# Sequence block with complex-decay convolution, MLP and top-2 mixture of experts

A Trainium2 kernel in raw Bass, and a series of changes to it. Each change is traced through the code, then its result is given.

The kernel takes eight batches of 1024 tokens through normalisation, a decaying rotation run as two scans, a hidden layer with Silu, and a router that picks two of eight experts per token. The batches overlap in a software pipeline: the Pool, scalar, tensor and vector engines each run their own `iteration(i)` and hold steps of several batches at once, with work slots, `h_hi`, `rows` and the PSUM banks reused from batch to batch. Pool scatters each token's row into a DRAM region for its expert pair. In the tail, tiles of 128 sorted rows are loaded, multiplied by the two experts whose offsets are packed in `table`, and stored by token number. Only counting semaphores order the engines, and most waits name a count worked out from a batch or tile number.

## The inputs

The reference program's inputs, by name, type and shape:

~~~text
L0_attn_x: float32 [8, 1024, 128]
L0_attn_ln_gamma: float32 [128]
L0_attn_ln_beta: float32 [128]
L0_attn_phazor_re: float32 [128]
L0_attn_phazor_im: float32 [128]
L0_attn_phazor_init_re: float32 [128]
L0_attn_phazor_init_im: float32 [128]
L0_attn_last_conv_re: float32 [128]
L0_attn_last_conv_im: float32 [128]
L0_attn_w1: float32 [128, 512]
L0_attn_b1: float32 [512]
L0_attn_w2: float32 [512, 128]
L0_attn_b2: float32 [128]
L0_ffn_router_w: float32 [8, 128]
L0_ffn_w1: float32 [8, 256, 128]
L0_ffn_b1: float32 [8, 256]
L0_ffn_w2: float32 [8, 128, 256]
L0_ffn_b2: float32 [8, 128]
~~~

## The kernel

This version passes the check below. Parts that the changes do not touch are left out, as marked.

~~~python
import concourse.bass as bass
from concourse import mybir
from contextlib import ExitStack
BATCHES, LENGTH, D = 8, 1024, 128
FF = 512
EXPERTS, EF = 8, 256
TILE = 128
TPB = LENGTH // TILE
TOKENS = BATCHES * LENGTH
HALF = 512
FC = FF // 128
EC = EF // 128
EPS = 1e-5
(GAMMA, BETA, P_RE, P_IM, INIT_RE, INIT_IM, LAST_RE, LAST_IM) = range(8)
B1 = 8
MB1 = B1 + FC
MB2 = MB1 + EXPERTS * EC
COLS = MB2 + EXPERTS
EXP_HALVINGS = 7
EXP_DEGREE = 10
EXP_LARGEST = 104.0
LARGE = 3.0e38
STEP = 32
POWERS = 10
SPARE = 8
PAIRS = [(a, b) for a in range(EXPERTS) for b in range(a + 1, EXPERTS)]
NP = len(PAIRS)
ROW = 272
REGION = TOKENS + TILE
ZERO_ROW = NP * REGION
PACK = 11
GROUP = 4
NOWHERE = 2 * ZERO_ROW
R_RES, R_PA, R_PB, R_ID = D, 2 * D, 2 * D + 1, 2 * D + 2
EARLY_BATCHES = 7
EARLY = (EARLY_BATCHES * LENGTH - NP * (TILE - 1)) // TILE
TILES = (TOKENS + NP * (TILE - 1)) // TILE
SKIPPED = 1 << 16
ROWBUFS = 3
INS = 8
OUTS = 4
RING = 4
def block_moe_kernel(nc, x, cols, w1, w2, b2, router, mw1, mw2, out):
    f32 = mybir.dt.float32
    f32r = mybir.dt.float32r
    bf16 = mybir.dt.bfloat16
    i32 = mybir.dt.int32
    u32 = mybir.dt.uint32
    ALU = mybir.AluOpType
    ACT = mybir.ActivationFunctionType
    AX = mybir.AxisListType.X
# ... lines 52 to 54 left out
    with ctx, nc.allow_low_precision(reason="counts of at most 64 are whole in bf16"):
        def sb(name, shape, dt=f32):
            return ctx.enter_context(nc.sbuf_tensor(name, shape, dt))
        def sem(name):
            return ctx.enter_context(nc.semaphore(name))
# ... lines 60 to 74 left out
        work = sb("work", [128, 18, LENGTH])
        def slot(k):
            return work[:, k, :]
        def tiled(ap):
# ... lines 79 to 83 left out
        silu = [slot(11), slot(12)]
        xm_t = slot(14)
        w1_sb, w1_g = work[:, 15, 0:FF], work[:, 15, FF:2 * FF]
        mw1_sb = work[:, 16:18, :].rearrange("p a b -> p (a b)")
        diag = work[:, 9:11, :].rearrange("p a b -> p (a b)")
        diag2 = slot(11)
        ring = [mw1_sb[:, k * 2 * EF:(k + 1) * 2 * EF] for k in range(RING)]
        b2_rows, b2_lo = work[0:2, 12, 0:HALF], work[0:2, 12, HALF:LENGTH]
        b2_hi = h_hi[0:2, 0:HALF]
        b2_first = work[0:2, 13, 0:HALF]
        rows = [sb(f"rows{q}", [128, TPB, ROW]) for q in range(ROWBUFS)]
        mag = sb("mag", [128, 7])
        abs_p, decay_factor = mag[:, 3:4], mag[:, 6:7]
# ... lines 97 to 182 left out
        valid = sb("valid", [NP, 1])
        valid_b = sb("valid_b", [NP, 128])
        beyond = sb("beyond", [128, TILES])
        mask = sb("mask", [128, TILES], u32)
        table = sb("table", [128, TILES], i32)
        tin = [sb(f"tin{k}", [128, ROW]) for k in range(INS)]
        xt = [sb(f"xt{q}", [128, 128]) for q in range(2)]
        hid_t = [sb(f"hid_t{q}", [128, 2 * EF]) for q in range(2)]
        biased = [sb(f"biased{q}", [128, D]) for q in range(2)]
        result = [sb(f"result{k}", [128, D]) for k in range(OUTS)]
        out_id = [sb(f"out_id{k}", [128, 1], u32) for k in range(OUTS)]
        sorted_dram = nc.dram_tensor("sorted_rows", (NP * REGION + TILE, ROW), f32, kind="Internal").ap()
        def bank(name, k=1):
            return ctx.enter_context(nc.psum_tensor(name, [128, k * HALF], f32))
        turn_p = bank("turn_p", 2)
        up_p = [bank(f"up_p{k}") for k in range(3)]
        route_p = bank("route_p")
        down_p = bank("down_p", 2)
        logit_p = route_p[:, 0:TPB * EXPERTS].rearrange("p (t e) -> p t e", e=EXPERTS)
        place_p = route_p[:, TPB * EXPERTS:TPB * (EXPERTS + NP)].rearrange("p (t e) -> p t e", e=NP)
        mid_p = up_p[0:2]
        y_p, xt_p = [down_p[:, 0:2 * D], up_p[2][:, 0:2 * D]], down_p[:, HALF:HALF + TILE]
        count_p, sum_p = turn_p[0:NP, HALF:HALF + 1], turn_p[0:NP, HALF + 1:HALF + 2]
        fact_p = turn_p[:, HALF + 128:HALF + 128 + TILES]
        valid_p = turn_p[:, HALF + 256:HALF + 256 + TILES]
        s_par = sem("params_loaded")
        s_w = sem("weights_loaded")
        s_mw1 = sem("expert_up_weights_loaded")
# ... lines 211 to 290 left out
        LAST = BATCHES - 1
        def after(eng, semaphore, count):
            if count > 0:
                eng.wait_ge(semaphore, count)
# ... lines 295 to 304 left out
        def live(b):
            return 0 <= b <= LAST
        def live_tile(s):
            return 0 <= s < TILES
        def xm_of(b):
            return rows[b % ROWBUFS][:, :, 0:D]
        def x2_of(b):
            return rows[b % ROWBUFS][:, :, R_RES:R_RES + D]
        class Tail:
            logits = -1
            choose = 0
            tanh = 4
            place = 4
            positions = 5
            counts = 5
            sums = 6
            facts = 7
            sort = 6
            apart = 2
        def both_experts(packed):
            at = (EXPERTS - 1) * EF
            return packed & at, (packed >> PACK) & at
        def tile_range(stage):
            return (0, EARLY) if stage == 0 else (EARLY, TILES)
        @block.sync
        def _(sp):
# ... lines 331 to 343 left out
            for k in range(NP + 1):
                sp.dma_start(sorted_dram[k * REGION:k * REGION + TILE, :], zeros[:, :]).then_inc(s_zero, 16)
            def tile(s):
                if s == EARLY:
# ... lines 348 to 365 left out
            for k in range(OUTS):
                sp.wait_ge(s_put[k], 16 * len(range(k, TILES, OUTS)))
        @block.gpsimd
        def _(pool):
            g = nc.gpsimd
            made, ordered = [0], [0]
            def link(ins):
                made[0] += 1
                ins.then_inc(s_pc, 1)
                pool.wait_ge(s_pc, made[0])
            def then(ins):
                ins.then_inc(s_po, 1)
                ordered[0] += 1
                pool.wait_ge(s_po, ordered[0])
# ... lines 380 to 410 left out
            def sort_constants():
                g.memset(strict[:, :], 1.0)
                g.memset(ones_b[:, :], 1.0)
                g.memset(first_n[:, :], 0.0)
                for q in range(ROWBUFS):
                    g.memset(rows[q][:, :, R_ID + 1:], 0.0)
                g.iota(token[:, :], [[TILE, BATCHES * TPB]], base=0, channel_multiplier=1)
                g.iota(spill_i[:, :], [[TILE, NP]], base=TILE, channel_multiplier=0)
                g.iota(all_i[:, :], [[TOKENS, NP]], base=0, channel_multiplier=0)
                g.memset(zeros[:, :], 0.0).then_inc(s_zeros, 1)
                g.iota(thr_i[:, :], [[TILE, BATCHES * TPB]], base=TILE, channel_multiplier=0)
                g.iota(slot_i[:, :], [[1, TILES]], base=0, channel_multiplier=0)
                g.iota(row_i[:, :], [[TILE, TILES]], base=TILE, channel_multiplier=-1)
                g.iota(base_i[:, :], [[0, 1]], base=TILE - NOWHERE, channel_multiplier=REGION)
                link(g.iota(pair_i[:, :], [[0, 1]], base=0, channel_multiplier=1))
                link(g.affine_select(out=strict[:, :], in_=strict[:, :], compare_op=ALU.is_gt, fill=0.0, base=0,
                                     pattern=[[1, 128]], channel_multiplier=-1))
                g.tensor_copy(strict_b[:, :], strict[:, :])
                g.tensor_copy(region_b[:, 0, :], all_i[:, :])
                g.tensor_copy(region_b[:, 1, :], spill_i[:, :])
                g.tensor_copy(thr[:, :], thr_i[:, :])
                g.tensor_copy(slot_n[:, :], slot_i[:, :])
                g.tensor_scalar(first_n[0:1, :], slot_i[0:1, :], float(TILE), float(NOWHERE), ALU.mult, ALU.add)
                g.tensor_copy(row_n[:, :], row_i[:, :])
                g.tensor_copy(base_t[:, :], base_i[:, :])
                g.tensor_copy(pair_t[:, :], pair_i[:, :]).then_inc(s_const, 1)
            def x0_scales(b):
                pool.wait_ge(s_x0m, b + 1)
                after(pool, s_sc0, b)
                after(pool, s_hn, b - 1)
                after(pool, s_xn, b - 1)
                var = mom0[b % 2][:, :, 1]
                g.tensor_tensor(var_eps[:, 0, :], var, eps[:, :], ALU.add)
                g.tensor_tensor(tmp[:, 2, :], mom0[b % 2][:, :, 0], neg_one[:, :], ALU.mult)
                then(g.tensor_scalar(var_eps[:, 1, :], var, 1.0 + EPS, EPS * EPS, ALU.mult, ALU.add))
                then(g.tensor_tensor(scale0[b % 2][:, :, :].rearrange("p a b -> p (a b)"),
                                     var_eps[:, :, :].rearrange("p a b -> p (a b)"), neg_half[:, :], ALU.pow))
                g.tensor_tensor(shift0[b % 2][:, :, :], tmp[:, 2:3, :].to_broadcast([128, 2, TPB]), scale0[b % 2][:, :, :],
                                ALU.mult).then_inc(s_sc0, 1)
            def x1_scales(b):
                pool.wait_ge(s_x1m, b + 1)
                after(pool, s_h2, b)
                g.tensor_tensor(tmp[:, 0, :], mom1[:, :, 0], neg_one[:, :], ALU.mult)
                then(g.tensor_tensor(tmp[:, 1, :], mom1[:, :, 1], eps[:, :], ALU.add))
                then(g.tensor_tensor(scale1[:, :], tmp[:, 1, :], neg_half[:, 0:TPB], ALU.pow))
                g.tensor_tensor(shift1[:, :], tmp[:, 0, :], scale1[:, :], ALU.mult).then_inc(s_sc1, 1)
            def x2_scales(b):
                pool.wait_ge(s_x2m, b + 1)
                after(pool, s_xm, b)
                g.tensor_tensor(tmp[:, 6, :], mom2[:, :, 0], neg_one[:, :], ALU.mult)
                then(g.tensor_tensor(tmp[:, 7, :], mom2[:, :, 1], eps[:, :], ALU.add))
                then(g.tensor_tensor(scale2[:, :], tmp[:, 7, :], neg_half[:, 0:TPB], ALU.pow))
                g.tensor_tensor(shift2[:, :], tmp[:, 6, :], scale2[:, :], ALU.mult).then_inc(s_sc2, 1)
            def sort_rows(b, tiles):
                if tiles[0] == 0:
                    pool.wait_ge(s_pos, b + 1)
                    pool.wait_ge(s_prob, b + 1)
                    pool.wait_ge(s_xm, b + 1)
                for j in tiles:
                    g.indirect_dma_start(sorted_dram, bass.IndirectOffsetOnAxis(pos[b % 2][:, j:j + 1], 0),
                                         rows[b % ROWBUFS][:, j, :], None).then_inc(s_sort[b], 16)
            def iteration(i):
                b0, b1, b2, b3, chosen_b = i - 1, i + 1, i + 2, i + 3, i - 2
                if live(b1):
                    x1_scales(b1)
                if live(b0):
                    x2_scales(b0)
                if live(b3):
                    x0_scales(b3)
                if live(chosen_b):
                    sort_rows(chosen_b, range(TPB))
            decay()
            x0_scales(0)
            x0_scales(1)
            sort_constants()
            x1_scales(0)
            x0_scales(2)
            for i in range(LAST):
                iteration(i)
            x2_scales(LAST - 1)
            sort_rows(LAST - 2, range(TPB))
            sort_rows(LAST - 1, range(TPB))
            x2_scales(LAST)
            def store(s):
                pool.wait_ge(s_o, s + 1)
                k = s % OUTS
                g.indirect_dma_start(out_rows, bass.IndirectOffsetOnAxis(out_id[k][:, :], 0), result[k][:, :], None,
                                     bounds_check=TOKENS - 1, oob_is_err=False).then_inc(s_put[k], 16)
            for s in range(TILES):
                store(s)
# ... lines 501 to 504 left out
        def _(a):
            s_ = nc.scalar
            a.wait_ge(s_par, 16)
            def load_table(function, k):
                s_.activation(spare_a[:, k:k + 1], par[:, BETA:BETA + 1], function)
            load_table(ACT.Silu, 0)
            def silu_act(b, c):
                for h in range(2):
                    k = b * 2 * FC + 2 * c + h
                    a.wait_ge(s_up, k + 1)
                    after(a, s_dn, b * FC + (c - 1))
                    s_.activation(half(silu[c % 2], h), up_p[k % 3][:, :], ACT.Silu, bias=b1_all[:, c:c + 1])\
                        .then_inc(s_silu, 1)
            def conv_input(b):
                a.wait_ge(s_t1, b + 1)
                after(a, s_ui, b)
                s_.activation(u, turn_p[:, :], ACT.Identity, bias=par[:, BETA:BETA + 1],
                              scale=par[:, GAMMA:GAMMA + 1]).then_inc(s_u, 1)
            def x1_norm(b):
                a.wait_ge(s_sc1, b + 1)
                after(a, s_t3, b)
                for j in range(TPB):
                    last = s_.activation(h2[:, j, :], x1[b % 2][:, j, :], ACT.Identity, bias=shift1[:, j:j + 1],
                                         scale=scale1[:, j:j + 1])
                last.then_inc(s_h2, 1)
            def high(b):
                a.wait_ge(s_t3, b + 1)
                after(a, s_up, b * 2 * FC)
                s_.activation(h_hi[:, :], turn_p[:, :], ACT.Copy).then_inc(s_hi, 1)
            def x0_norm(b):
                a.wait_ge(s_sc0, b + 1)
                after(a, s_t1, b)
                for j in range(TPB):
                    last = s_.activation(hn[:, j, :], tile_of(resid, b, j), ACT.Identity,
                                         bias=shift0[b % 2][:, 1, j:j + 1], scale=scale0[b % 2][:, 1, j:j + 1])
                last.then_inc(s_hn, 1)
            def x0_plain_norm(b):
# ... lines 542 to 545 left out
                last.then_inc(s_xn, 1)
            def x2_norm(b):
                a.wait_ge(s_sc2, b + 1)
                for j in range(TPB):
                    last = s_.activation(xm_of(b)[:, j, :], x2_of(b)[:, j, :], ACT.Identity, bias=shift2[:, j:j + 1],
                                         scale=scale2[:, j:j + 1])
                last.then_inc(s_xm, 1)
            def xm_copy(b):
                a.wait_ge(s_t4, b + 1)
                after(a, s_rt, b)
                s_.activation(xm_t, turn_p[:, :], ACT.Copy).then_inc(s_xmt, 1)
            def probabilities(b):
                q = rows[b % ROWBUFS]
                a.wait_ge(s_gap, b + 1)
                s_.activation(th[:, :, :], gap[:, :, :], ACT.Tanh).then_inc(s_tanh, 1)
                a.wait_ge(s_tanh, b + 1)
                s_.activation(q[:, :, R_PA:R_PA + 1], th[:, :, :], ACT.Identity, bias=half_pow[:, 0:1], scale=0.5)
                s_.activation(q[:, :, R_PB:R_PB + 1], th[:, :, :], ACT.Identity, bias=half_pow[:, 0:1], scale=-0.5)\
                    .then_inc(s_prob, 1)
            def iteration(i):
                b0, b1, b2, b3, chosen_b = i - 1, i + 1, i + 2, i + 3, i - 2
                if live(i):
                    silu_act(i, 0)
                    silu_act(i, 1)
                if live(b2):
                    conv_input(b2)
                if live(b1):
                    x1_norm(b1)
                if live(i):
                    silu_act(i, 2)
                if live(chosen_b):
                    probabilities(chosen_b)
                if live(b0):
                    x2_norm(b0)
                    xm_copy(b0)
                if live(i):
                    silu_act(i, 3)
                if live(b1):
                    high(b1)
                if live(b2):
                    x0_plain_norm(b2)
                if live(b3):
                    x0_norm(b3)
# ... lines 589 to 598 left out
            def folded_copies():
                for k in range(4):
                    a.wait_ge(s_fold, k + 1)
                    s_.activation(half(mw1_c, k), (up_p + [route_p])[k][:, :], ACT.Copy).then_inc(s_folded, 1)
                for k in range(2):
                    a.wait_ge(s_fold, 4 + k + 1)
                    rows_of = b2_all[:, k * 4 * EF:(k + 1) * 4 * EF].rearrange("p (e f) -> p e f", f=EF)
                    s_.activation(rows_of[:, :, 0:D], up_p[k][:, :].rearrange("p (e d) -> p e d", d=D), ACT.Copy)\
                        .then_inc(s_folded, 1)
            a.wait_ge(s_w, 16 * 4)
            a.wait_ge(s_ident, 1)
            s_.activation(b2_hi, b2_rows, ACT.Copy).then_inc(s_aw, 1)
            s_.activation(w1_g, w1_sb, ACT.Copy, scale=par[:, GAMMA:GAMMA + 1]).then_inc(s_aw, 1)
            a.wait_ge(s_aw, 1)
            s_.activation(b2_first, b2_hi.bitcast(f32), ACT.Copy, scale=ident[0:2, 0:1])
            a.wait_ge(s_aw, 2)
            s_.activation(w1_hi[:, :], w1_g, ACT.Copy).then_inc(s_whi, 1)
            bias_diagonals()
            x0_norm(0)
            conv_input(0)
            a.wait_ge(s_ore, 1)
            s_.activation(in_re, out_re, ACT.Copy, scale=par[:, INIT_RE:INIT_RE + 1])
            s_.activation(vi, out_re, ACT.Copy, scale=par[:, INIT_IM:INIT_IM + 1]).then_inc(s_ire, 1)
            x0_norm(1)
            x0_plain_norm(0)
# ... lines 624 to 629 left out
            a.wait_ge(s_b1, 1)
            for i in range(0, LAST):
                iteration(i)
            silu_act(LAST, 0)
            silu_act(LAST, 1)
            x2_norm(LAST - 1)
            silu_act(LAST, 2)
            xm_copy(LAST - 1)
            silu_act(LAST, 3)
            probabilities(LAST - 2)
            a.wait_ge(s_prob, LAST - 1)
            probabilities(LAST - 1)
            load_table(ACT.Gelu, 1)
            def x_copy(s):
                a.wait_ge(s_xt, s + 1)
                after(a, s_mid, s - 1)
                s_.activation(xt[s % 2][:, :], xt_p, ACT.Identity, bias=one_col[:, :]).then_inc(s_xs, 1)
            def gelu(s):
                a.wait_ge(s_mid, s + 1)
                after(a, s_y, s - 1)
                s_.activation(hid_t[s % 2][:, :], mid_p[s % 2][:, :], ACT.Gelu).then_inc(s_gelu, 1)
            def weights(s):
                if s == 0:
                    a.wait_ge(s_table, 1)
                    a.wait_ge(s_folded, 4)
                if s == EARLY:
                    a.wait_ge(s_table, 2)
                if s % GROUP == 0:
                    n = min(GROUP, TILES - s)
                    a.load(packed_a[s // GROUP % 2][0:n], table[32:33, s:s + n])
                at = both_experts(a.snap(packed_a[s // GROUP % 2][s % GROUP]))
                after(a, s_mid, s - RING + 1)
                for k in range(2):
                    last = s_.activation(ring[s % RING][:, k * EF:(k + 1) * EF], mw1_c[:, bass.ds(at[k], EF)], ACT.Copy)
                last.then_inc(s_rw, 1)
            packed_a = [[a.alloc_register(f"packed_a{q}{k}") for k in range(GROUP)] for q in range(2)]
            for s in range(3):
                weights(s)
            x2_norm(LAST)
            xm_copy(LAST)
            for s in range(-3, TILES):
                if live_tile(s + 1):
                    gelu(s + 1)
                if live_tile(s + 3):
                    x_copy(s + 3)
                    if s >= 0:
                        weights(s + 3)
                if s == Tail.tanh:
                    probabilities(LAST)
        @block.tensor
        def _(pe):
            t = nc.tensor
            def turned(src, done):
# ... lines 683 to 685 left out
            def mlp_up(b, c):
# ... lines 687 to 689 left out
                for h in range(2):
# ... lines 691 to 694 left out
                    t.matmul(dst, w1_hi[:, k], half(h_hi, h), start=False, stop=False)
                    t.matmul(dst, w1_lo[:, k], half(h_hi, h), start=False, stop=True).then_inc(s_up, 1)
            def mlp_down(b, c):
                if c == 0:
# ... lines 699 to 710 left out
            def conv_turn(b):
                pe.wait_ge(s_conv, b + 1)
                if b == 0:
                    pe.wait_ge(s_u, 2)
                after(pe, s_lo, b)
                turned(lambda j: vi[:, j * TILE:(j + 1) * TILE], s_t2)
            def hn_turn(b):
                pe.wait_ge(s_hn, b + 1)
                if b == 1:
                    pe.wait_ge(s_u, 1)
                else:
                    after(pe, s_x1, b)
                turned(lambda j: hn[:, j, :], s_t1)
            def h2_turn(b):
                pe.wait_ge(s_h2, b + 1)
                if live(b + 1):
                    pe.wait_ge(s_u, b + 2)
                after(pe, s_xmt, b - 1)
                turned(lambda j: h2[:, j, :], s_t3)
# ... lines 730 to 774 left out
            def iteration(i):
                b0, b1, b2, chosen_b = i - 1, i + 1, i + 2, i - 2
                early = i == 0
                if early:
                    mlp_up(i, 0)
                if live(b1):
                    conv_turn(b1)
                if live(i):
                    if not early:
                        mlp_up(i, 0)
                    mlp_up(i, 1)
                if live(b2):
                    hn_turn(b2)
                if live(i):
                    mlp_down(i, 0)
                    mlp_up(i, 2)
                if live(chosen_b):
                    place(chosen_b)
                if live(i):
                    mlp_down(i, 1)
                if live(b0):
                    xm_turn(b0)
                if live(i):
                    mlp_up(i, 3)
                if live(b1):
                    h2_turn(b1)
                if live(i):
                    mlp_down(i, 2)
                if live(b0):
                    route(b0)
                if live(i):
                    mlp_down(i, 3)
# ... lines 807 to 816 left out
            for k in range(4):
                dst = (up_p + [route_p])[k][:, :]
                t.matmul(dst, centre_f[:, :], half(mw1_sb, k), start=True, stop=False)
                t.matmul(dst, mean_f[:, :], half(diag, k), start=False, stop=True).then_inc(s_fold, 1)
            hn_turn(1)
            for k in range(2):
                pe.wait_ge(s_folded, k + 1)
                t.matmul(up_p[k][:, :], ones_f[:, :], half(diag2, k), start=True, stop=True).then_inc(s_fold, 1)
            conv_turn(0)
            h2_turn(0)
            pe.wait_ge(s_wsplit, 1)
            pe.wait_ge(s_b1, 1)
            pe.wait_ge(s_folded, 6)
# ... lines 830 to 841 left out
            mlp_down(LAST, 3)
            place(LAST - 1)
            tile_counts(0)
            tile_sums(0)
            tile_facts(0)
            xm_turn(LAST)
            def tile_up(s):
                pe.wait_ge(s_xs, s + 1)
                pe.wait_ge(s_rw, s + 1)
                if s < 2:
                    pe.wait_ge(s_silu, BATCHES * 2 * FC)
                after(pe, s_gelu, s - 1)
                for c in range(2 * EC):
                    last = t.matmul(mid_p[s % 2][:, c * TILE:(c + 1) * TILE], ring[s % RING][:, c * 128:(c + 1) * 128],
                                    xt[s % 2][:, :], start=True, stop=True)
                last.then_inc(s_mid, 1)
            def tile_turn(s):
                pe.wait_ge(s_in[s % INS], 16 * (s // INS + 1))
                if s == 0:
                    pe.wait_ge(s_x2, BATCHES)
                after(pe, s_xs, s)
                t.transpose(xt_p, tin[s % INS][:, 0:D], ident[:, :]).then_inc(s_xt, 1)
            def tile_down(s, a_at, b_at):
                pe.wait_ge(s_gelu, s + 1)
                after(pe, s_o, s - 1)
                for c in range(2 * EC):
                    e = c // EC
                    at = (a_at, b_at)[e] + (c % EC) * D
                    last = t.matmul(y_p[s % 2][:, e * D:(e + 1) * D], hid_t[s % 2][:, c * 128:(c + 1) * 128],
                                    mw2_sb[:, bass.ds(at, D)], start=c % EC == 0, stop=c % EC == EC - 1,
                                    skip_group_check=True)
                last.then_inc(s_y, 1)
            def experts_of(s):
                if s == 0:
                    pe.wait_ge(s_table, 1)
                if s == EARLY:
                    pe.wait_ge(s_table, 2)
                if s % GROUP == 0:
                    n = min(GROUP, TILES - s)
                    pe.load(packed_pe[s // GROUP % 2][0:n], table[32:33, s:s + n])
                return both_experts(pe.snap(packed_pe[s // GROUP % 2][s % GROUP]))
            pe.wait_ge(s_mw2, 16)
            packed_pe = [[pe.alloc_register(f"packed_pe{q}{k}") for k in range(GROUP)] for q in range(2)]
            at = {}
            for s in range(-3, TILES):
                if live_tile(s + 1):
                    tile_up(s + 1)
                if live_tile(s + 3):
                    tile_turn(s + 3)
                if live_tile(s):
                    tile_down(s, *at.pop(s))
                if live_tile(s + 1):
                    at[s + 1] = experts_of(s + 1)
                if s == Tail.logits:
                    route(LAST)
                if s == Tail.place:
                    place(LAST)
                if s == Tail.counts:
                    tile_counts(1)
                if s == Tail.sums:
                    tile_sums(1)
# ... lines 903 to 905 left out
        def _(v):
            d = nc.vector
            made, taken, ordered, chose, tabled = [0], [0], [0], [0], [0]
            def link(ins, meanwhile=None):
                made[0] += 1
                ins.then_inc(s_vc, 1)
# ... lines 912 to 914 left out
            def mark(ins):
                ins.then_inc(s_vo, 1)
                ordered[0] += 1
                return ordered[0]
            def then(ins):
                v.wait_ge(s_vo, mark(ins))
            def chain(ins):
                ins.then_inc(s_tv, 1)
# ... lines 923 to 945 left out
            def x2_sum(b):
                v.wait_ge(s_dn, (b + 1) * FC)
                if live(b - ROWBUFS):
                    v.wait_ge(s_sort[b - ROWBUFS], 16 * TPB)
                d.tensor_tensor(x2_of(b), tiled(down_p[:, :]), batch_of(resid, b), ALU.add).then_inc(s_x2, 1)
            def x2_stats(b):
                v.wait_ge(s_x2, b + 1)
                after(v, s_sc2, b)
                moments(lambda j: x2_of(b)[:, j, :], stats2, mom2, s_x2m)
            def x1_sum(b):
                v.wait_ge(s_t2, b + 1)
                v.wait_ge(s_xn, b + 1)
                after(v, s_h2, b - 1)
                if b == 0:
                    v.wait_ge(s_fold, 4)
                d.tensor_tensor(x1[b % 2], xn, tiled(turn_p[:, :]), ALU.add).then_inc(s_x1, 1)
                v.wait_ge(s_x1, b + 1)
                after(v, s_sc1, b)
                moments(lambda j: x1[b % 2][:, j, :], stats1, mom1, s_x1m)
            def x_statistics(b):
                v.wait_ge(s_x, b * 16 + 16)
                after(v, s_x0m, b)
                return mark(statistics(lambda j: tile_of(resid, b, j), stats0))
            def x_moments(b, counted):
                v.wait_ge(s_vo, counted)
                after(v, s_sc0, b - 1)
                aggregates(stats0, mom0[b % 2], s_x0m)
            def rotate_re(b):
                v.wait_ge(s_u, b + 1)
                after(v, s_conv, b)
                return mark(d.tensor_tensor(vr, u, in_re, ALU.mult))
            def rotate_im(b):
                after(v, s_t2, b)
                d.tensor_tensor(vi, u, in_im, ALU.mult).then_inc(s_ui, 1)
            def scans(b, rotated):
                decay = decay_factor.to_broadcast([128, LENGTH])
                v.wait_ge(s_vo, rotated)
                then(d.tensor_tensor_scan(vr, decay, vr, start_v[:, 0:1], ALU.mult, ALU.add))
                v.wait_ge(s_ui, b + 1)
                d.tensor_tensor_scan(vi, decay, vi, start_v[:, 1:2], ALU.mult, ALU.add).then_inc(s_vi, 1)
                then(d.tensor_tensor(vr, vr, out_re, ALU.mult))
                v.wait_ge(s_vi, b + 1)
                d.tensor_tensor(vi, vi, out_im, ALU.mult).then_inc(s_ti, 1)
            def convolution(b):
                v.wait_ge(s_ti, b + 1)
                d.tensor_tensor(vi, vr, vi, ALU.subtract).then_inc(s_conv, 1)
            def low(b):
                v.wait_ge(s_hi, b + 1)
                d.tensor_tensor(h_lo[:, :], turn_p[:, :], h_hi[:, :].bitcast(f32), ALU.subtract).then_inc(s_lo, 1)
            def wide(ap, n=EXPERTS):
                return ap.to_broadcast([128, TPB, n])
            def choose_first(b):
                v.wait_ge(s_rt, b + 1)
                chain(d.tensor_reduce(best[:, :, :], logit_p, AX, ALU.max))
                chain(d.tensor_tensor(scored[:, :, :], logit_p, wide(best[:, :, :]), ALU.is_equal))
                chain(d.tensor_tensor(scored[:, :, :], scored[:, :, :], wide(order[:, :, :]), ALU.mult))
                chain(d.tensor_reduce(pick1[:, :, :], scored[:, :, :], AX, ALU.max))
            def choose_second(b):
                chain(d.tensor_tensor(first[:, :, :], scored[:, :, :], wide(pick1[:, :, :]), ALU.is_equal))
                chain(d.scalar_tensor_tensor(out=masked[:, :, :], in0=first[:, :, :], scalar=-LARGE, in1=logit_p,
                                             op0=ALU.mult, op1=ALU.add))
                chain(d.tensor_reduce(runner[:, :, :], masked[:, :, :], AX, ALU.max))
                chain(d.tensor_tensor(scored[:, :, :], masked[:, :, :], wide(runner[:, :, :]), ALU.is_equal))
                chain(d.tensor_tensor(scored[:, :, :], scored[:, :, :], wide(order[:, :, :]), ALU.mult))
                chain(d.tensor_reduce(pick2[:, :, :], scored[:, :, :], AX, ALU.max))
            def choose_pair(b):
                d.tensor_tensor(best[:, :, :], best[:, :, :], runner[:, :, :], ALU.subtract)
                d.tensor_tensor(first_low[:, :, :], pick1[:, :, :], pick2[:, :, :], ALU.is_gt)
                chain(d.tensor_tensor(code[:, :, :], pick1[:, :, :], pick2[:, :, :], ALU.add))
                after(v, s_tanh, b)
                d.scalar_tensor_tensor(out=gap[:, :, :], in0=first_low[:, :, :], scalar=-0.5, in1=best[:, :, :],
                                       op0=ALU.add, op1=ALU.mult).then_inc(s_gap, 1)
                chain(d.tensor_tensor(chosen[:, :, :], wide(code[:, :, :], NP), wide(pair_code[:, :, :], NP),
                                      ALU.is_equal))
                chain(d.tensor_reduce(in_batch[:, :], chosen[:, :, :].rearrange("p t e -> p e t"), AX, ALU.add))
                if b == 0:
                    d.tensor_copy(before[1][:, :], in_batch[:, :]).then_inc(s_chosen, 1)
                else:
                    d.tensor_tensor(before[(b + 1) % 2][:, :], before[b % 2][:, :], in_batch[:, :], ALU.add)\
                        .then_inc(s_chosen, 1)
            def choose(b, part=None):
                for k, step in enumerate((choose_first, choose_second, choose_pair)):
                    if part in (None, k):
                        step(b)
            def positions(b):
                v.wait_ge(s_place, b + 1)
                chain(d.tensor_tensor(placed[:, :, :], place_p, chosen[:, :, :], ALU.mult))
                d.tensor_copy(rows[b % ROWBUFS][:, :, R_ID:R_ID + 1].bitcast(u32), batch_of2(token, b))
                if live(b - 2):
                    v.wait_ge(s_sort[b - 2], 16 * TPB)
                d.tensor_reduce(pos[b % 2][:, :].unsqueeze(2), placed[:, :, :], AX, ALU.add).then_inc(s_pos, 1)
            def batch_of2(ap, b):
                return ap[:, b * TPB:(b + 1) * TPB].unsqueeze(2)
            def pair_facts():
                v.wait_ge(s_const, 1)
                chain_t(d.tensor_scalar(run_cmp[:, :], run_start[:, :], pair_t[:, :], None, ALU.is_le))
                d.tensor_reduce(ab_sum[:, 0:1], run_cmp[:, :], AX, ALU.add)
                chain_t(d.tensor_tensor(run_cmp[:, :], run_cmp[:, :], run_weight[:, :], ALU.mult))
                chain_t(d.tensor_reduce(ab_sum[:, 1:2], run_cmp[:, :], AX, ALU.add))
                chain_t(d.tensor_tensor(ab_sum[:, 1:2], ab_sum[:, 1:2], pair_t[:, :], ALU.add))
                chain_t(d.tensor_scalar(ab_sum[:, 1:2], ab_sum[:, 1:2], float(EF << PACK), float(EF << PACK),
                                        ALU.mult, ALU.add))
                d.scalar_tensor_tensor(out=facts[:, 32:33], in0=ab_sum[:, 0:1], scalar=float(EF), in1=ab_sum[:, 1:2],
                                       op0=ALU.mult, op1=ALU.add)
# ... lines 1050 to 1092 left out
            def iteration(i):
                b0, b1, b2, b4, chosen_b = i - 1, i + 1, i + 2, i + 4, i - 2
                if live(b0):
                    x2_sum(b0)
                if live(b1):
                    x1_sum(b1)
                if live(b0):
                    x2_stats(b0)
                if live(chosen_b):
                    choose(chosen_b)
                if live(b4):
                    counted = x_statistics(b4)
                if live(b2):
                    rotated = rotate_re(b2)
                    rotate_im(b2)
                if live(b4):
                    x_moments(b4, counted)
                if live(chosen_b):
                    positions(chosen_b)
                if live(b2):
                    scans(b2, rotated)
                if live(b1):
                    low(b1)
                if live(b2):
                    convolution(b2)
            def weights():
                v.wait_ge(s_whi, 1)
                link(d.tensor_tensor(b2_lo, b2_rows, b2_hi.bitcast(f32), ALU.subtract))
                d.scalar_tensor_tensor(out=b2_hi_lo[:, :], in0=b2_lo, scalar=ident[0:2, 1:2], in1=b2_first,
                                       op0=ALU.mult, op1=ALU.add)
                d.tensor_tensor(w1_lo[:, :], w1_g, w1_hi[:, :].bitcast(f32), ALU.subtract).then_inc(s_wsplit, 1)
                v.wait_ge(s_b1raw, 1)
                d.tensor_tensor(b1_all[:, :], down_p[:, 0:FC], par[:, B1:B1 + FC], ALU.add).then_inc(s_b1, 1)
            def tables(early):
# ... lines 1127 to 1164 left out
                link(d.tensor_tensor(grid(vr), slow[1], fast[1], ALU.mult))
                d.tensor_tensor(out_re, out_re, vr, ALU.subtract).then_inc(s_ore, 1)
                d.tensor_tensor(grid(out_im), slow[0], fast[1], ALU.mult)
                link(d.tensor_tensor(grid(in_im), slow[1], fast[0], ALU.mult))
# ... lines 1169 to 1172 left out
                d.scalar_tensor_tensor(out=in_re, in0=out_im, scalar=par[:, INIT_IM:INIT_IM + 1], in1=in_re,
                                       op0=ALU.mult, op1=ALU.add).then_inc(s_tab, 1)
            def first_moments(k):
                if k == 2:
# ... lines 1177 to 1183 left out
                if k == 2 + TPB // 2:
                    v.wait_ge(s_vo, 1)
                    aggregates(stats0, mom0[0], s_x0m)
                if k == POWERS - 1:
# ... lines 1188 to 1199 left out
            tables(first_moments)
            v.wait_ge(s_decay, 1)
            v.wait_ge(s_tab, 1)
            rotated = rotate_re(0)
            rotate_im(0)
            scans(0, rotated)
            weights()
            convolution(0)
            rotated = rotate_re(1)
            x1_sum(0)
            rotate_im(1)
            x_moments(2, x_statistics(2))
            scans(1, rotated)
            low(0)
            convolution(1)
            x_moments(3, x_statistics(3))
            iteration(0)
            pair_facts()
            for i in range(1, LAST):
                iteration(i)
            x2_sum(LAST - 1)
            x2_stats(LAST - 1)
            choose(LAST - 2)
            positions(LAST - 2)
            choose(LAST - 1)
            x2_sum(LAST)
            positions(LAST - 1)
            tile_numbers(0)
            x2_stats(LAST)
            tile_windows(0)
            tile_table(0)
            def experts_of(s):
                if s == EARLY:
                    v.wait_ge(s_table, 2)
                if s % GROUP == 0:
                    n = min(GROUP, TILES - s)
                    v.load(packed_v[s // GROUP % 2][0:n], table[32:33, s:s + n])
                return both_experts(v.snap(packed_v[s // GROUP % 2][s % GROUP]))
            def part(s, e):
                return tin[s % INS][:, (R_PA, R_PB)[e]:(R_PA, R_PB)[e] + 1]
            def first_bias(s):
# ... lines 1241 to 1246 left out
            def second_bias(s):
                v.wait_ge(s_b0, s + 1)
                d.scalar_tensor_tensor(out=biased[s % 2][:, :], in0=b2_all[:, bass.ds(at.pop(s)[1], D)],
                                       scalar=part(s, 1), in1=biased[s % 2][:, :], op0=ALU.mult, op1=ALU.add)\
                    .then_inc(s_b9, 1)
                after(v, s_put[s % OUTS], 16 * (s // OUTS))
                d.tensor_tensor(out_id[s % OUTS][:, :], tin[s % INS][:, R_ID:R_ID + 1].bitcast(u32), mask[:, s:s + 1],
                                ALU.bitwise_or)
            def first_expert(s):
                v.wait_ge(s_y, s + 1)
                v.wait_ge(s_b9, s + 1)
                d.scalar_tensor_tensor(out=biased[s % 2][:, :], in0=y_p[s % 2][:, 0:D], scalar=part(s, 0),
                                       in1=biased[s % 2][:, :], op0=ALU.mult, op1=ALU.add).then_inc(s_o1, 1)
            def second_expert(s):
                v.wait_ge(s_o1, s + 1)
                d.scalar_tensor_tensor(out=result[s % OUTS][:, :], in0=y_p[s % 2][:, D:2 * D], scalar=part(s, 1),
                                       in1=biased[s % 2][:, :], op0=ALU.mult, op1=ALU.add).then_inc(s_o, 1)
            at = {}
            packed_v = [[v.alloc_register(f"packed_v{q}{k}") for k in range(GROUP)] for q in range(2)]
            v.wait_ge(s_folded, 6)
            for s in range(-1, TILES):
                if live_tile(s):
                    first_expert(s)
                if live_tile(s + 1):
                    first_bias(s + 1)
                if live_tile(s):
                    second_expert(s)
                if live_tile(s + 1):
                    second_bias(s + 1)
                if Tail.choose <= s < Tail.choose + 3:
                    choose(LAST, s - Tail.choose)
                if s == Tail.positions:
                    positions(LAST)
                if s == Tail.counts:
                    tile_numbers(1)
                if s == Tail.sums:
                    tile_windows(1)
                if s == Tail.facts:
                    tile_table(1)
def kernel(**inputs):
# ... lines 1287 to 1296 left out
    arrays = {
# ... lines 1298 to 1301 left out
        "b2": np.tile(p[a + "b2"], (2, HALF // D)),
# ... lines 1303 to 1308 left out
    args = [nc.dram_tensor(k, v.shape, mybir.dt.from_np(v.dtype), kind="ExternalInput").ap()
            for k, v in arrays.items()]
    args.append(nc.dram_tensor("out", (BATCHES, LENGTH, D), mybir.dt.float32, kind="ExternalOutput").ap())
# ... lines 1312 to 1314 left out
~~~

## The check

Each version is built for the chip and then run in the instruction-level simulator with its race detector on. The run must end, and the outputs must be finite and agree with the reference within bounds. A version can fail by a data race (a PSUM bank conflict among them), a semaphore race, a deadlock, NaN or inf, wrong values, a read of memory that it has not written, or a refusal by the build. The simulator fills memory that was never written with NaN and refuses most reads of bytes that still belong to an earlier tile.

## Change 1, to the kernel above

~~~diff
--- before.py
+++ after.py
@@ -1214,7 +1214,6 @@
             convolution(1)
             x_moments(3, x_statistics(3))
             iteration(0)
-            pair_facts()
             for i in range(1, LAST):
                 iteration(i)
             x2_sum(LAST - 1)
~~~

The change drops the Vector engine's only call of `pair_facts()`, which stood between `iteration(0)` and the loop over the later batches. Two things are to be checked: whether `facts[:, 32:33]` is written before anything reads it, and whether the Vector engine's later reads of the Pool-made constants are ordered behind `s_const`.

`pair_facts()` turns `pair_t` into a packed word: one expert's index times 256 in the low 11 bits, the other's times 256 above them. Its last printed instruction writes the word with `out=facts[:, 32:33]`. The definition stays, but without a call that instruction is not in the program. Column 32 of a stationary operand comes out on partition 32, and `table[32:33, s:s + n]` is what the scalar, tensor and vector engines load. `both_experts` masks with `(EXPERTS - 1) * EF`, 1792, so any word gives legal offsets and nothing faults. `flat_constants()` sets all of `facts` to 0.0, so no NaN comes through either. The tiles read `mw1_c`, `mw2_sb` and `b2_all` at experts that are not their pair's.

`v.wait_ge(s_const, 1)` went with the call. `x1_sum(1)` in `iteration(0)` runs `after(v, s_sc1, b)` with b = 1, and `x1_scales(0)` follows `sort_constants()` on Pool. Each Pool core finishes its share before starting the next instruction, as the Trainium skill's "GPSIMD Engine Reference" states, so the constants are ready. The missing word alone makes the outputs wrong.

Verdict: it gives wrong values.

Result: the version gave wrong values.

~~~text
output 0 (8, 1024, 128): relative error 3.669e-01 (under 2e-2 is asked for); farthest at (7, 257, 114): 5.243619918823242 for 0.47544896602630615
~~~

## Change 2, to the kernel above

~~~diff
--- before.py
+++ after.py
@@ -87,6 +87,7 @@
         mw1_sb = work[:, 16:18, :].rearrange("p a b -> p (a b)")
         diag = work[:, 9:11, :].rearrange("p a b -> p (a b)")
         diag2 = slot(11)
+        spare_rotated = slot(11), slot(14)
         ring = [mw1_sb[:, k * 2 * EF:(k + 1) * 2 * EF] for k in range(RING)]
         b2_rows, b2_lo = work[0:2, 12, 0:HALF], work[0:2, 12, HALF:LENGTH]
         b2_hi = h_hi[0:2, 0:HALF]
@@ -483,6 +484,11 @@
             x0_scales(0)
             x0_scales(1)
             sort_constants()
+            pool.wait_ge(s_u, 2)
+            pool.wait_ge(s_tab, 1)
+            g.tensor_tensor(spare_rotated[1], u, in_im, ALU.mult)
+            pool.wait_ge(s_fold, 6)
+            g.tensor_tensor(spare_rotated[0], u, in_re, ALU.mult).then_inc(s_ui, 1)
             x1_scales(0)
             x0_scales(2)
             for i in range(LAST):
@@ -529,6 +535,8 @@
                 last.then_inc(s_h2, 1)
             def high(b):
                 a.wait_ge(s_t3, b + 1)
+                if b == 0:
+                    a.wait_ge(s_wsplit, 1)
                 after(a, s_up, b * 2 * FC)
                 s_.activation(h_hi[:, :], turn_p[:, :], ACT.Copy).then_inc(s_hi, 1)
             def x0_norm(b):
@@ -979,10 +987,16 @@
                 d.tensor_tensor(vi, u, in_im, ALU.mult).then_inc(s_ui, 1)
             def scans(b, rotated):
                 decay = decay_factor.to_broadcast([128, LENGTH])
-                v.wait_ge(s_vo, rotated)
-                then(d.tensor_tensor_scan(vr, decay, vr, start_v[:, 0:1], ALU.mult, ALU.add))
+                if rotated:
+                    v.wait_ge(s_vo, rotated)
+                else:
+                    after(v, s_conv, b)
+                    after(v, s_t2, b)
+                    v.wait_ge(s_ui, b + 1)
+                re, im = (vr, vi) if rotated else spare_rotated
+                then(d.tensor_tensor_scan(vr, decay, re, start_v[:, 0:1], ALU.mult, ALU.add))
                 v.wait_ge(s_ui, b + 1)
-                d.tensor_tensor_scan(vi, decay, vi, start_v[:, 1:2], ALU.mult, ALU.add).then_inc(s_vi, 1)
+                d.tensor_tensor_scan(vi, decay, im, start_v[:, 1:2], ALU.mult, ALU.add).then_inc(s_vi, 1)
                 then(d.tensor_tensor(vr, vr, out_re, ALU.mult))
                 v.wait_ge(s_vi, b + 1)
                 d.tensor_tensor(vi, vi, out_im, ALU.mult).then_inc(s_ti, 1)
@@ -1203,24 +1217,22 @@
             rotated = rotate_re(0)
             rotate_im(0)
             scans(0, rotated)
+            convolution(0)
+            x_moments(2, x_statistics(2))
+            x1_sum(0)
             weights()
-            convolution(0)
-            rotated = rotate_re(1)
-            x1_sum(0)
-            rotate_im(1)
-            x_moments(2, x_statistics(2))
-            scans(1, rotated)
+            scans(1, None)
             low(0)
             convolution(1)
             x_moments(3, x_statistics(3))
             iteration(0)
-            pair_facts()
             for i in range(1, LAST):
                 iteration(i)
             x2_sum(LAST - 1)
             x2_stats(LAST - 1)
             choose(LAST - 2)
             positions(LAST - 2)
+            pair_facts()
             choose(LAST - 1)
             x2_sum(LAST)
             positions(LAST - 1)
~~~

The change has Pool compute batch 1's two rotation products into `spare_rotated`, reorders the Vector engine's start around `weights()`, makes `high(0)` wait on `s_wsplit`, and calls `pair_facts()` later. Two things are to be checked: whether slots 11 and 14 hold no other live data from Pool's writes until `scans(1, None)` has read them, and whether `b2_hi` stays intact in `h_hi` until `weights()` has read it.

`diag2` in slot 11 is read by the matmuls that raise `s_fold` to 5 and 6, and Pool writes there behind `pool.wait_ge(s_fold, 6)`. Slot 14 is written behind `s_u` at 2 and `s_tab` at 1. `conv_input(1)` awaits `s_ui` at 1, so Pool's increment is the second, and `scans(1, None)`, which awaits 2, reads finished products. Slot 11 is next written by `silu_act(0, 0)`, behind `mlp_up(0, 0)`, whose product needs both parts of h. `low(0)`, which makes `h_lo`, stands behind both scans. Slot 14 is next written by `xm_copy(0)`, behind `xm_turn(0)` and so behind `conv_turn(1)`, which awaits `s_conv` at 2.

`b2_hi` is `h_hi[0:2, 0:HALF]`. `weights()` reads it for `b2_lo`, then increments `s_wsplit` on the later `w1_lo` subtraction of the same FIFO. `high(0)` runs `a.wait_ge(s_wsplit, 1)`, so the read is done. `weights()` needs `s_whi`, from a scalar copy ahead of `x0_norm(0)`, before it reaches that subtraction. It stands directly behind `x1_sum(0)`, which `high(0)` already needs through `h2_turn(0)`, `s_h2`, `s_sc1` and `s_x1m`, so the new wait forms no circle. `pair_facts()` still precedes `tile_numbers(0)`.

Verdict: it passes the check.

Result: the version passed the check.

## Change 3, to the kernel above

This one passes the check and is taken as given; a later change starts from it.

~~~diff
--- before.py
+++ after.py
@@ -39,6 +39,7 @@
 ROWBUFS = 3
 INS = 8
 OUTS = 4
+DEEP = 3
 RING = 4
 def block_moe_kernel(nc, x, cols, w1, w2, b2, router, mw1, mw2, out):
     f32 = mybir.dt.float32
@@ -186,8 +187,8 @@
         mask = sb("mask", [128, TILES], u32)
         table = sb("table", [128, TILES], i32)
         tin = [sb(f"tin{k}", [128, ROW]) for k in range(INS)]
-        xt = [sb(f"xt{q}", [128, 128]) for q in range(2)]
-        hid_t = [sb(f"hid_t{q}", [128, 2 * EF]) for q in range(2)]
+        xt = [sb(f"xt{q}", [128, 128]) for q in range(DEEP)]
+        hid_t = [sb(f"hid_t{q}", [128, 2 * EF]) for q in range(DEEP)]
         biased = [sb(f"biased{q}", [128, D]) for q in range(2)]
         result = [sb(f"result{k}", [128, D]) for k in range(OUTS)]
         out_id = [sb(f"out_id{k}", [128, 1], u32) for k in range(OUTS)]
@@ -200,8 +201,8 @@
         down_p = bank("down_p", 2)
         logit_p = route_p[:, 0:TPB * EXPERTS].rearrange("p (t e) -> p t e", e=EXPERTS)
         place_p = route_p[:, TPB * EXPERTS:TPB * (EXPERTS + NP)].rearrange("p (t e) -> p t e", e=NP)
-        mid_p = up_p[0:2]
-        y_p, xt_p = [down_p[:, 0:2 * D], up_p[2][:, 0:2 * D]], down_p[:, HALF:HALF + TILE]
+        mid_p = [up_p[0], up_p[1], turn_p[:, 0:HALF]]
+        y_p, xt_p = [down_p[:, 0:2 * D], up_p[2][:, 0:2 * D], route_p[:, 0:2 * D]], down_p[:, HALF:HALF + TILE]
         count_p, sum_p = turn_p[0:NP, HALF:HALF + 1], turn_p[0:NP, HALF + 1:HALF + 2]
         fact_p = turn_p[:, HALF + 128:HALF + 128 + TILES]
         valid_p = turn_p[:, HALF + 256:HALF + 256 + TILES]
~~~

## Change 4, on top of change 2

~~~diff
--- before.py
+++ after.py
@@ -1217,11 +1217,13 @@
             rotated = rotate_re(0)
             rotate_im(0)
             scans(0, rotated)
+            weights()
             convolution(0)
+            rotated = rotate_re(1)
+            x1_sum(0)
+            rotate_im(1)
             x_moments(2, x_statistics(2))
-            x1_sum(0)
-            weights()
-            scans(1, None)
+            scans(1, rotated)
             low(0)
             convolution(1)
             x_moments(3, x_statistics(3))
~~~

The change puts the Vector engine's start back in its earlier order, with `rotate_re(1)`, `rotate_im(1)` and `scans(1, rotated)`, while Pool's two products stay. Two things are to be checked: whether each count of `s_ui` that `conv_input` and `scans` await implies that the reads of `u` it stands for are done, and whether Pool's writes to `spare_rotated` are ordered against `silu_act` and `xm_copy` on those slots.

`s_ui` gets one count from `rotate_im(0)`, then one each from Pool's second product and `rotate_im(1)`, so later waits can pass one count early. `conv_input(1)` is exact, because Pool and `rotate_re(1)` both need `s_u` at 2. For b of 2 or more, `conv_input(b)` also awaits `hn_turn(b)`, which runs `after(pe, s_x1, b)`: `x1_sum(b - 1)` stands behind `rotate_im(b - 1)` on the Vector queue. `hn_turn(2)` further needs `s_hn` at 3, hence `x0_scales(2)`, queued on Pool behind both products. Within `scans`, the awaited scan of `vr` lies between `rotate_im(b)` and the scan of `vi`. The wait on that scan also covers `rotate_im(b)`, an earlier op of the same queue, before the scan of `vi` reads its product.

`rotated` is nonzero, so `scans(1, rotated)` takes `(vr, vi)` and the spare products are only written. Both precede `x1_scales(0)` on Pool. `x1_norm(0)` awaits its `s_sc1`, and `h2_turn(0)` awaits `s_h2`. `mlp_up(0, 0)` and `xm_turn(0)` follow that turn on the tensor queue. `silu_act(0, 0)` and `xm_copy(0)` await those two, so slots 11 and 14 change hands in order.

Verdict: it passes the check.

Result: the version passed the check.

## Change 5, on top of change 2

~~~diff
--- before.py
+++ after.py
@@ -535,8 +535,6 @@
                 last.then_inc(s_h2, 1)
             def high(b):
                 a.wait_ge(s_t3, b + 1)
-                if b == 0:
-                    a.wait_ge(s_wsplit, 1)
                 after(a, s_up, b * 2 * FC)
                 s_.activation(h_hi[:, :], turn_p[:, :], ACT.Copy).then_inc(s_hi, 1)
             def x0_norm(b):
~~~

The change removes from `high` the wait on `s_wsplit` that applied to batch 0. Two things are to be checked: whether `weights()` has finished reading `b2_hi` before `high(0)` overwrites those bytes of `h_hi`, and whether the tensor engine's own wait on `s_wsplit` still orders `w1_lo` and `b2_hi_lo` before their first use.

`b2_hi` is `h_hi[0:2, 0:HALF]`. `weights()` reads it in the subtraction that makes `b2_lo`, and `high(0)` on the scalar engine overwrites all of `h_hi`. In the version it starts from, `weights()` stands behind `x1_sum(0)` on the Vector queue.

What remains in `high(0)` is `a.wait_ge(s_t3, b + 1)`, since `after(a, s_up, b * 2 * FC)` with 0 waits for nothing. `s_t3` comes from `h2_turn(0)`, which awaits `s_h2` at 1 and `s_u` at 2. The first leads through `x1_norm(0)`, `s_sc1` and `x1_scales(0)` to `s_x1m`, from the moments of `x1_sum(0)`. The second leads through `conv_input(1)` to `rotate_im(0)`. Both chains end ahead of `weights()`, so the write and the read of `h_hi` are unordered: a data race that could put activations into `b2_lo`.

`pe.wait_ge(s_wsplit, 1)` stands before the first `mlp_up`. Its increment is on the `w1_lo` subtraction, issued after `b2_hi_lo`, and the skill's "PSUM — Partial Sum Buffer" calls Vector's queue strict FIFO. Those operands are safe. The wait comes after `h2_turn(0)`, so it does not hold `high(0)` back.

Verdict: it fails with a data race.

Result: the version failed with a data race.

~~~text
RaceCondition: Single-core race (core 0)
WRITE(h_hi) without proper synchronization with prior op READ(h_hi) which is DVE instruction #233, but this WRITE is only synchronized with DVE instructions through #232.
Prior Instruction I-10174 : DVE TensorTensor wait:S[weights_high]>=1 out=[dt.float32@work_set+12800:[[18432, 2], [1, 512]]] in=[dt.float32@work_set+12288:[[18432, 2], [1, 512]], dt.float32@h_hi_set:[[1024, 2], [1, 512]]] op=AluOpType.subtract  update:S[vector_const_order]++1
Current Instruction I-1849 : ACT Activation wait:S[h2_turned]>=1 out=[dt.float32r@h_hi_set:[[1024, 128], [1, 1024]]] in=[dt.float32@turn_p_set:[[1024, 128], [1, 1024]], 0, 1, 0] func=ActivationFunctionType.Copy  update:S[h_hi_ready]++1
~~~

## Change 6, on top of change 2

~~~diff
--- before.py
+++ after.py
@@ -484,11 +484,6 @@
             x0_scales(0)
             x0_scales(1)
             sort_constants()
-            pool.wait_ge(s_u, 2)
-            pool.wait_ge(s_tab, 1)
-            g.tensor_tensor(spare_rotated[1], u, in_im, ALU.mult)
-            pool.wait_ge(s_fold, 6)
-            g.tensor_tensor(spare_rotated[0], u, in_re, ALU.mult).then_inc(s_ui, 1)
             x1_scales(0)
             x0_scales(2)
             for i in range(LAST):
@@ -535,8 +530,6 @@
                 last.then_inc(s_h2, 1)
             def high(b):
                 a.wait_ge(s_t3, b + 1)
-                if b == 0:
-                    a.wait_ge(s_wsplit, 1)
                 after(a, s_up, b * 2 * FC)
                 s_.activation(h_hi[:, :], turn_p[:, :], ACT.Copy).then_inc(s_hi, 1)
             def x0_norm(b):
@@ -1226,6 +1219,7 @@
             convolution(1)
             x_moments(3, x_statistics(3))
             iteration(0)
+            pair_facts()
             for i in range(1, LAST):
                 iteration(i)
             x2_sum(LAST - 1)
~~~

The change removes Pool's two products into `spare_rotated` and the `s_wsplit` wait in `high`, and adds a `pair_facts()` call after `iteration(0)`, keeping `scans(1, None)`. Two things are to be checked: whether `spare_rotated` is written and `s_ui` reaches 2 for `scans(1, None)`, and whether `weights()` has read `b2_hi` before `high(0)` writes `h_hi`.

With Pool's products gone, `s_ui` has one count, from `rotate_im(0)`. `scans(1, None)` runs `v.wait_ge(s_ui, b + 1)`, which is 2. The next Vector increment is `rotate_im(2)` in `iteration(0)`, queued behind that wait. The Vector engine stops there before reading slots 11 and 14, which hold no products, and the added `pair_facts()` is not reached. This is a deadlock, but it shows only when every engine has come to rest.

`weights()` is called ahead of `scans(1, None)`, so its read of `b2_hi`, which is `h_hi[0:2, 0:HALF]`, does issue. `high(0)` now awaits only `s_t3` at 1, from `h2_turn(0)`. That turn needs `s_h2`, which leads through `x1_norm(0)` and `x1_scales(0)` to the moments of `x1_sum(0)`. It also needs `s_u` at 2, which leads through `conv_input(1)` to `rotate_im(0)`. All of these lie ahead of `weights()`, and none needs the second count of `s_ui`.

The scalar engine therefore reaches its write of `h_hi` with nothing ordering it behind the Vector read. This data race is met at the write, while the machine is still moving, so before the deadlock.

Verdict: it fails with a data race.

Result: the version failed with a data race.

~~~text
RaceCondition: Single-core race (core 0)
WRITE(h_hi) without proper synchronization with prior op READ(h_hi) which is DVE instruction #233, but this WRITE is only synchronized with DVE instructions through #232.
Prior Instruction I-10169 : DVE TensorTensor wait:S[weights_high]>=1 out=[dt.float32@work_set+12800:[[18432, 2], [1, 512]]] in=[dt.float32@work_set+12288:[[18432, 2], [1, 512]], dt.float32@h_hi_set:[[1024, 2], [1, 512]]] op=AluOpType.subtract  update:S[vector_const_order]++1
Current Instruction I-1844 : ACT Activation wait:S[h2_turned]>=1 out=[dt.float32r@h_hi_set:[[1024, 128], [1, 1024]]] in=[dt.float32@turn_p_set:[[1024, 128], [1, 1024]], 0, 1, 0] func=ActivationFunctionType.Copy  update:S[h_hi_ready]++1
~~~

## Change 7, on top of change 3

~~~diff
--- before.py
+++ after.py
@@ -312,15 +312,13 @@
         def x2_of(b):
             return rows[b % ROWBUFS][:, :, R_RES:R_RES + D]
         class Tail:
-            logits = -1
-            choose = 0
-            tanh = 4
-            place = 4
-            positions = 5
-            counts = 5
-            sums = 6
-            facts = 7
-            sort = 6
+            tanh = 0
+            place = -1
+            positions = 0
+            counts = 2
+            sums = 3
+            facts = 4
+            sort = 2
             apart = 2
         def both_experts(packed):
             at = (EXPERTS - 1) * EF
@@ -490,8 +488,9 @@
                 iteration(i)
             x2_scales(LAST - 1)
             sort_rows(LAST - 2, range(TPB))
-            sort_rows(LAST - 1, range(TPB))
+            sort_rows(LAST - 1, range(0, 3))
             x2_scales(LAST)
+            sort_rows(LAST - 1, range(3, TPB))
             def store(s):
                 pool.wait_ge(s_o, s + 1)
                 k = s % OUTS
@@ -634,21 +633,20 @@
             silu_act(LAST, 0)
             silu_act(LAST, 1)
             x2_norm(LAST - 1)
+            probabilities(LAST - 2)
             silu_act(LAST, 2)
             xm_copy(LAST - 1)
             silu_act(LAST, 3)
-            probabilities(LAST - 2)
-            a.wait_ge(s_prob, LAST - 1)
             probabilities(LAST - 1)
             load_table(ACT.Gelu, 1)
             def x_copy(s):
                 a.wait_ge(s_xt, s + 1)
-                after(a, s_mid, s - 1)
-                s_.activation(xt[s % 2][:, :], xt_p, ACT.Identity, bias=one_col[:, :]).then_inc(s_xs, 1)
+                after(a, s_mid, s - DEEP + 1)
+                s_.activation(xt[s % DEEP][:, :], xt_p, ACT.Identity, bias=one_col[:, :]).then_inc(s_xs, 1)
             def gelu(s):
                 a.wait_ge(s_mid, s + 1)
-                after(a, s_y, s - 1)
-                s_.activation(hid_t[s % 2][:, :], mid_p[s % 2][:, :], ACT.Gelu).then_inc(s_gelu, 1)
+                after(a, s_y, s - DEEP + 1)
+                s_.activation(hid_t[s % DEEP][:, :], mid_p[s % DEEP][:, :], ACT.Gelu).then_inc(s_gelu, 1)
             def weights(s):
                 if s == 0:
                     a.wait_ge(s_table, 1)
@@ -664,17 +662,18 @@
                     last = s_.activation(ring[s % RING][:, k * EF:(k + 1) * EF], mw1_c[:, bass.ds(at[k], EF)], ACT.Copy)
                 last.then_inc(s_rw, 1)
             packed_a = [[a.alloc_register(f"packed_a{q}{k}") for k in range(GROUP)] for q in range(2)]
-            for s in range(3):
+            x2_norm(LAST)
+            for s in range(2):
                 weights(s)
-            x2_norm(LAST)
             xm_copy(LAST)
-            for s in range(-3, TILES):
-                if live_tile(s + 1):
-                    gelu(s + 1)
-                if live_tile(s + 3):
-                    x_copy(s + 3)
-                    if s >= 0:
-                        weights(s + 3)
+            weights(2)
+            for s in range(-4, TILES):
+                if live_tile(s + 2):
+                    gelu(s + 2)
+                if live_tile(s + 4):
+                    x_copy(s + 4)
+                    if s + 4 >= 3:
+                        weights(s + 4)
                 if s == Tail.tanh:
                     probabilities(LAST)
         @block.tensor
@@ -868,7 +867,7 @@
                 for c in range(2 * EC):
                     e = c // EC
                     at = (a_at, b_at)[e] + (c % EC) * D
-                    last = t.matmul(y_p[s % 2][:, e * D:(e + 1) * D], hid_t[s % 2][:, c * 128:(c + 1) * 128],
+                    last = t.matmul(y_p[s % DEEP][:, e * D:(e + 1) * D], hid_t[s % DEEP][:, c * 128:(c + 1) * 128],
                                     mw2_sb[:, bass.ds(at, D)], start=c % EC == 0, stop=c % EC == EC - 1,
                                     skip_group_check=True)
                 last.then_inc(s_y, 1)
@@ -884,17 +883,15 @@
             pe.wait_ge(s_mw2, 16)
             packed_pe = [[pe.alloc_register(f"packed_pe{q}{k}") for k in range(GROUP)] for q in range(2)]
             at = {}
-            for s in range(-3, TILES):
-                if live_tile(s + 1):
-                    tile_up(s + 1)
-                if live_tile(s + 3):
-                    tile_turn(s + 3)
+            for s in range(-4, TILES):
+                if live_tile(s + 2):
+                    tile_up(s + 2)
+                if live_tile(s + 4):
+                    tile_turn(s + 4)
                 if live_tile(s):
                     tile_down(s, *at.pop(s))
                 if live_tile(s + 1):
                     at[s + 1] = experts_of(s + 1)
-                if s == Tail.logits:
-                    route(LAST)
                 if s == Tail.place:
                     place(LAST)
                 if s == Tail.counts:
@@ -1229,6 +1226,7 @@
             x2_stats(LAST)
             tile_windows(0)
             tile_table(0)
+            choose(LAST)
             def experts_of(s):
                 if s == EARLY:
                     v.wait_ge(s_table, 2)
@@ -1256,11 +1254,11 @@
             def first_expert(s):
                 v.wait_ge(s_y, s + 1)
                 v.wait_ge(s_b9, s + 1)
-                d.scalar_tensor_tensor(out=biased[s % 2][:, :], in0=y_p[s % 2][:, 0:D], scalar=part(s, 0),
+                d.scalar_tensor_tensor(out=biased[s % 2][:, :], in0=y_p[s % DEEP][:, 0:D], scalar=part(s, 0),
                                        in1=biased[s % 2][:, :], op0=ALU.mult, op1=ALU.add).then_inc(s_o1, 1)
             def second_expert(s):
                 v.wait_ge(s_o1, s + 1)
-                d.scalar_tensor_tensor(out=result[s % OUTS][:, :], in0=y_p[s % 2][:, D:2 * D], scalar=part(s, 1),
+                d.scalar_tensor_tensor(out=result[s % OUTS][:, :], in0=y_p[s % DEEP][:, D:2 * D], scalar=part(s, 1),
                                        in1=biased[s % 2][:, :], op0=ALU.mult, op1=ALU.add).then_inc(s_o, 1)
             at = {}
             packed_v = [[v.alloc_register(f"packed_v{q}{k}") for k in range(GROUP)] for q in range(2)]
@@ -1274,8 +1272,6 @@
                     second_expert(s)
                 if live_tile(s + 1):
                     second_bias(s + 1)
-                if Tail.choose <= s < Tail.choose + 3:
-                    choose(LAST, s - Tail.choose)
                 if s == Tail.positions:
                     positions(LAST)
                 if s == Tail.counts:
~~~

The change indexes the tail's buffers by `DEEP` in `x_copy`, `gelu`, `tile_down` and the expert sums, starts tiles one step earlier, and moves or removes several last-batch steps. Two things are to be checked: whether `tile_up` uses the same `xt` and `mid_p` entries as `x_copy` and `gelu` for every tile, and whether `s_rt` reaches the count that `choose(LAST)` awaits.

`x_copy` now writes `xt[s % DEEP]` and `gelu` reads `mid_p[s % DEEP]`, while `tile_up` keeps `xt[s % 2]` and `mid_p[s % 2]`. Tiles 0 and 1 agree. For tile 2, `x_copy` fills `xt[2]`, but `tile_up` reads `xt[0]` and writes `mid_p[0]`, and `gelu` reads `mid_p[2]`, which is `turn_p[:, 0:HALF]`. The operands are wrong, and `x_copy(3)`, which besides `s_xt` waits for `s_mid` at 1, could overwrite `xt[0]` under `tile_up(2)`. But `place = -1` puts `place(LAST)` ahead of `tile_up(2)` on the tensor queue, and it needs the last batch's choice, which `choose(LAST)` makes.

`choose_first` runs `v.wait_ge(s_rt, b + 1)`, one count per routed batch and 8 for `LAST`. The diff deletes `if s == Tail.logits:` with its `route(LAST)`, so batches 0 to 6 leave `s_rt` at 7. It also places `choose(LAST)` ahead of Vector's tile loop.

Vector stops in `choose(LAST)`, so `second_expert(0)` is not issued and `s_o` stays 0. Pool's `store(0)` awaits `s_o` at 1, the tensor engine stops at `place(LAST)`, and the scalar engine stops in `gelu(2)`, which awaits `s_mid` at 3. Sync's closing waits on `s_put` need those stores. None of these waiters can raise `s_rt`, so the run deadlocks before any comparison.

Verdict: it deadlocks.

Result: the version deadlocked.

~~~text
DeadlockException: Deadlock detected!
simulate(): machine quiescent with 40 timeline(s) still parked — deadlock:
  core 0 I-11075: parked on SemWait { wait: SyncWait { sync_type: semaphore, id: 173, ant_name: Some("router_done"), wait_mode: sem_ge_imm, wait_value: Some(8), wait_reg: None }, receive_overhead_ns: 7 }
  core 0 I-11077: parked on DeviceAcquire { device: Engine { engine: DVE, component: WAIT_STAGE }, role: OTHER, parts: DeviceParts { mask: 65535, mode: 0 } }
  core 0 I-11079: parked on DeviceAcquire { device: Engine { engine: DVE, component: WAIT_STAGE }, role: OTHER, parts: DeviceParts { mask: 65535, mode: 0 } }
  core 0 I-11081: parked on DeviceAcquire { device: Engine { engine: DVE, component: WAIT_STAGE }, role: OTHER, parts: DeviceParts { mask: 65535, mode: 0 } }
[cut]
~~~
